# Linear-attention time mixing followed by a top-two mixture-of-experts layer

A Trainium2 kernel in raw Bass, and a series of changes to it. Each change is traced through the code, then its result is given.

Phase A takes 4096 tokens in 16 steps of 256. Each step works on several pipeline stages at once: `front` is step `s`, `att` is `s - 1`, `post` is `s - 2` and `send` is `s - 3`. Every engine runs its own instruction stream, and `At.wait` turns a step number into a semaphore count, so `wait(eng, sem, GPS, g + 1)` asks for eight increments per finished step plus those of the current one. Eight PSUM tensors of one 2 KiB bank each hold projections, scores, sums and transposes; TensorE writes them, and VectorE and ScalarE read them. Phase B then runs the eight experts over the dispatched rows.

## The inputs

The reference program's inputs, by name, type and shape:

~~~text
L0_attn_x: float32 [4, 1024, 256]
L0_attn_time_maa_k: float32 [1, 1, 256]
L0_attn_time_maa_v: float32 [1, 1, 256]
L0_attn_time_maa_r: float32 [1, 1, 256]
L0_attn_time_maa_g: float32 [1, 1, 256]
L0_attn_time_decay: float32 [16, 1]
L0_attn_time_faaaa: float32 [16, 1]
L0_attn_Wr: float32 [256, 256]
L0_attn_Wk: float32 [256, 256]
L0_attn_Wv: float32 [256, 256]
L0_attn_Wg: float32 [256, 256]
L0_attn_Wo: float32 [256, 256]
L0_attn_ln_w: float32 [256]
L0_attn_ln_b: float32 [256]
L0_ffn_gate_w: float32 [8, 256]
L0_ffn_w1: float32 [8, 256, 896]
L0_ffn_w2: float32 [8, 896, 256]
L0_ffn_w3: float32 [8, 256, 896]
~~~

## The kernel

This version passes the check below. Parts that the changes do not touch are left out, as marked.

~~~python
from contextlib import ExitStack
import numpy as np
import concourse.bass as bass
from concourse import mybir
F32 = mybir.dt.float32
F32R = mybir.dt.float32r
I32 = mybir.dt.int32
U32 = mybir.dt.uint32
ALU = mybir.AluOpType
ACT = mybir.ActivationFunctionType
AX_X = mybir.AxisListType.X
P = 128
B, T, C = 4, 1024, 256
NTOK = B * T
H = 16
N = C // H
KT = C // P
Q = P
TPS = 2
W = TPS * Q
STEPS = NTOK // W
SPB = T // W
HG = 4
NG = H // HG
GPS = TPS * NG
HPB = H // KT
LN_EPS = 1e-5
GN_EPS = 1e-5 * 64
E = 8
F = 896
FT = F // P
CAP = T * 2 // E * 5 // 4
SLOTS = B * CAP
ST = SLOTS // P
ROW = C + E + 1
DROP = 1.0e6
WP = 4
NW = KT * F
WPC = NW // WP
RING = 4
CHUNKS = [(0, 2), (2, 4), (6, 4)]
NCH = len(CHUNKS)
REST = CHUNKS[0][1]
COMMON = ST - REST
class At:
    alone = {}
    def __init__(self, const, reg=None, least=0):
        self.const, self.reg, self.least = const, reg, least
    def __sub__(self, k):
        return At(self.const - k, self.reg, self.least)
    def __add__(self, k):
        return At(self.const + k, self.reg, self.least)
    def count(self, per=1, more=0):
        v = per * self.const + more
        return v if self.reg is None else self.reg * per + v
    def wait(self, eng, sem, per=1, more=0):
        v = self.count(per, more)
        if self.reg is None:
            if v > 0:
                eng.wait_ge(sem, v)
        else:
            assert per * (self.least + self.const) + more > 0
            eng.wait_ge(sem, v)
            if eng in At.alone:
                eng.sem_inc(At.alone[eng], 1)
    def valid(self, n):
        return self.reg is not None or 0 <= self.const < n
class Chain:
    def __init__(self, eng, sem):
        self.eng, self.sem, self.n = eng, sem, 0
    def add(self, ins):
        self.n += 1
        ins.then_inc(self.sem, 1)
    def sync(self):
        self.eng.wait_ge(self.sem, self.n)
    def link(self, ins):
        self.add(ins)
        self.sync()
    def reset(self):
        if self.n:
            self.sync()
            self.eng.sem_inc(self.sem, -self.n)
            self.n = 0
def build(nc, x, maa, decay_row, decay_ch, u_row, wrT, wkT, wvT, wgT, woT, lnw, lnb, gateT, w1, w2, w3, out):
    disp = nc.dram_tensor("disp", [E * SLOTS, ROW], F32).ap()
    persist = ExitStack()
    with persist:
        def tensors(ctx):
            def sb(name, shape, dt=F32):
                return ctx.enter_context(nc.sbuf_tensor(name, shape, dt))
            def ps(name, shape):
                return ctx.enter_context(nc.psum_tensor(name, shape, F32))
            return sb, ps
        sems = {}
        def sem(name):
            if name not in sems:
                sems[name] = persist.enter_context(nc.semaphore(name))
            return sems[name]
# ... lines 99 to 113 left out
def expert_views(w1, w3, w2):
    return [w1.rearrange("e (k p) f -> e p k f", p=P), w3.rearrange("e (k p) f -> e p k f", p=P),
            w2.rearrange("e (j p) c -> e p j c", p=P) if w2 is not None else None]
def phase_a(nc, sb, ps, ctx, sem, ident, x, maa, decay_row, decay_ch, u_row, weights, lnw, lnb, gateT, disp, out,
# ... lines 118 to 122 left out
    WV, WO = w_in_sb[2], w_in_sb[4]
# ... lines 124 to 154 left out
    EH = ST // 2
# ... lines 156 to 208 left out
    slot_i = [sb(f"slot_i{k}", [P, 2, TPS], I32) for k in range(2)]
    mixt = sb("mixt", [P, KT, W])
    pX = ps("pX", [P, KT, W])
    pO = ps("pO", [P, 512])
    pK = ps("pK", [P, 512])
    pA = ps("pA", [P, KT, W])
    pB = ps("pB", [P, KT, W])
    pS = [ps(f"pS{k}", [P, HG, Q]) for k in range(2)]
    pY = ps("pY", [P, KT, W])
    p_sums = pX[:, 0, 0:TPS * H].rearrange("p (t h) -> p t h", t=TPS)
    pO_tok = pO[:, :].rearrange("p (t c) -> p t c", t=TPS)
    pO_ch = pO[:, :].rearrange("p (k w) -> p k w", k=KT)
    pK_tok = pK[:, :].rearrange("p (t c) -> p t c", t=TPS)
    p_logit = pS[1][:, 0, 0:TPS * E].rearrange("p (t e) -> p t e", t=TPS)
    p_count = pS[0][:, 0, 0:TPS * E].rearrange("p (t e) -> p t e", t=TPS)
    p_total = pS[0][:, 0, TPS * E:(TPS + 1) * E]
    pA_tok = pA[:, :, :].rearrange("p a b -> p (a b)").rearrange("p (t c) -> p t c", t=TPS)
    p_kv = pA[:, :, :].rearrange("p a b -> p (a b)").rearrange("p (t k c) -> p t k c", t=TPS, k=KT)
    x_in = sem("x_in")
# ... lines 228 to 232 left out
    diff_ready = sem("diff_ready")
    mixed_ready, hi_ready, mix_ready = [[sem(f"{n}{k}") for k in range(4)] for n in ("mixed_ready", "hi_ready", "mix_ready")]
    w_hi_ready, w_lo_ready = sem("w_hi_ready"), sem("w_lo_ready")
    proj_done = [sem(f"proj_done{k}") for k in range(4)]
    rT_ready, kT_ready, v_ready, gT_ready = sem("rT_ready"), sem("kT_ready"), sem("v_ready"), sem("gT_ready")
    heads_ready, rdec_ready = sem("heads_ready"), sem("rdec_ready")
    kt_done, kdec_ready, kv_done, state_ready = sem("kt_done"), sem("kdec_ready"), sem("kv_done"), sem("state_ready")
    att_done, attm_ready, intra_done = sem("att_done"), sem("attm_ready"), sem("intra_done")
    ysq_ready, ssum_done, gvar_ready, yn_ready = sem("ysq_ready"), sem("ssum_done"), sem("gvar_ready"), sem("yn_ready")
    y_ready, grstd_ready, spread_done = sem("y_ready"), sem("grstd_ready"), sem("spread_done")
# ... lines 243 to 251 left out
    NCONST, NLATE = 1 + 4, 1 + 4
# ... lines 253 to 266 left out
    with nc.Block() as block:
        @block.sync
        def _(sp):
            sp.dma_start(x_ring[:, 0], x_view[0]).then_inc(x_in, 16)
            sp.dma_start(maa_sb[:], maa).then_inc(const_in, 16)
            for k in range(5):
                sp.dma_start(w_in_sb[k], weights[k].rearrange("(k p) c -> p k c", p=P)).then_inc(const_in if k < 4 else late_in, 16)
            for dst, src in ((gate_sb, gateT.rearrange("(k p) e -> p k e", p=P)), (lnw_sb, lnw), (lnb_sb, lnb), (u_sb, u_row)):
                sp.dma_start(dst[:], src).then_inc(late_in, 16)
# ... lines 276 to 284 left out
            def step(s):
                front, post = s, s - 2
                if post.valid(STEPS):
                    post.wait(sp, x1_ready, 1, 1)
                    post.wait(sp, x1_out, 16)
                    q = post.count()
                    dst = out_view[q] if post.reg is None else out_view[bass.ds(q, 1)].rearrange("o p t c -> p (o t) c")
                    sp.dma_start(dst, x1[post.const % 2][:]).then_inc(x1_out, 16)
                    new = post + RING
                    if new.valid(STEPS):
                        q = new.count()
                        src = x_view[q] if new.reg is None else x_view[bass.ds(q, 1)].rearrange("o p t c -> p (o t) c")
                        sp.dma_start(x_ring[:, new.const % RING], src).then_inc(x_in, 16)
                if front.valid(STEPS):
                    front.wait(sp, rT_ready, 1, 1)
                    front.wait(sp, att_done, GPS)
                    if front.const == 0 and front.reg is None:
                        sp.wait_ge(set_pool, 2)
                    for h in range(HPB):
                        sp.dma_start(r_heads[h * N:(h + 1) * N, :, h, :], rT[h * N:(h + 1) * N, :, :]).then_inc(heads_ready, 16)
            def first_weights():
                sp.wait_ge(empty_out, 16 * 2 * E)
# ... lines 307 to 313 left out
        def _(pool):
# ... lines 315 to 358 left out
            def step(s):
# ... lines 360 to 374 left out
                if front.valid(STEPS):
# ... lines 376 to 380 left out
                    chain.sync()
                    nc.gpsimd.tensor_tensor(mixt[:], mixt[:], xT[front.const % 2][:, :, 1:], ALU.add).then_inc(mixed_ready[3], 1)
                if post.valid(STEPS):
                    post.wait(pool, stat2_ready, 1, 1)
# ... lines 385 to 390 left out
                if front.valid(STEPS):
                    front.wait(pool, hi_ready[3], 1, 1)
                    nc.gpsimd.tensor_tensor(mix_lo[3][:], mixt[:], mix_hi[3][:].bitcast(F32), ALU.subtract).then_inc(mix_ready[3], 1)
                    front.wait(pool, intra_done, GPS)
                    front.wait(pool, rT_ready, 1, 1)
                    nc.gpsimd.tensor_tensor(
                        r_dec[:].rearrange("p k (t i) -> p k t i", i=Q), rT[:].rearrange("p k (t i) -> p k t i", i=Q),
                        rdecay[:].unsqueeze(2).to_broadcast([P, KT, TPS, Q]), ALU.mult).then_inc(rdec_ready, 1)
                if send.valid(STEPS) and s.const != STEPS:
                    scatter(send)
                if s.reg is None and s.const == STEPS:
                    for m in range(2):
                        for q in range(WP):
# ... lines 404 to 412 left out
        def _(act):
# ... lines 414 to 418 left out
            act.wait_ge(set_dve, 1)
            for h in range(H):
                nc.scalar.activation(dmask[:, h, :], lag[:], ACT.Exp, scale=lam_row[:, h:h + 1])
            for k in range(KT):
                nc.scalar.activation(rdecay[:, k, :], colf[:], ACT.Exp, scale=lam_ch[:, k:k + 1])
            nc.scalar.activation(kdecay[:], lam_row[:], ACT.Exp, scale=rest[:, 0:1])
            nc.scalar.activation(sdecay[:], lam_ch[:], ACT.Exp, scale=float(Q)).then_inc(set_act, 1)
            def step(s):
                nxt, front, att, post, send = s + 1, s, s - 1, s - 2, s - 3
                if front.valid(STEPS):
                    front.wait(act, xt_done, 1, 1)
                    front.wait(act, mixed_ready[2])
                    front.wait(act, mixed_ready[3])
                    nc.scalar.copy(xT[front.const % 2][:, :, 1:], pX[:]).then_inc(xT_ready, 1)
                if send.valid(STEPS):
                    send.wait(act, lsub_ready, 1, 1)
                    nc.scalar.activation(lexp[:], lsub[:], ACT.Exp).then_inc(lexp_ready, 1)
                if nxt.valid(STEPS):
                    nxt.wait(act, rstd1_ready, 1, 1)
                    nxt.wait(act, xt_done)
                    xa = x_ring[:, nxt.const % RING]
                    for t in range(TPS):
                        ins = nc.scalar.activation(xn[:, t, :], xa[:, t, :], ACT.Identity,
                                                   scale=rstd1[:, t:t + 1], bias=shift1[:, t:t + 1])
                    ins.then_inc(xn_ready, 1)
                if front.valid(STEPS):
                    for k in (0, 1, 3, 2):
                        front.wait(act, mixed_ready[k], 1, 1)
                        front.wait(act, proj_done[k])
                        nc.scalar.copy(mix_hi[k][:], mixt[:] if k == 3 else mixed[k % 2][:]).then_inc(hi_ready[k], 1)
                if post.valid(STEPS):
                    post.wait(act, rstd2_ready, 1, 1)
                    post.wait(act, sent[post.const % 2], 16 * TPS, -16 * TPS * (post.const % 2))
                    post.wait(act, x2t_done, 1, -1)
                    for t in range(TPS):
                        ins = nc.scalar.activation(row[post.const % 2][:, t, 0:C], x1[post.const % 2][:, t, :], ACT.Identity,
                                                   scale=rstd2[:, t:t + 1], bias=shift2[:, t:t + 1])
                    ins.then_inc(xn2_ready, 1)
                if att.valid(STEPS):
                    att.wait(act, intra_done, GPS, GPS)
                    att.wait(act, ssum_done)
                    nc.scalar.activation(ysq[:], pY[:], ACT.Square).then_inc(ysq_ready, 1)
                    att.wait(act, z_ready)
                    nc.scalar.copy(yn[:], pY[:]).then_inc(y_ready, 1)
                if front.valid(STEPS):
                    front.wait(act, proj_done[0], 1, 1)
                    front.wait(act, heads_ready, 16 * HPB)
                    front.wait(act, rdec_ready)
                    nc.scalar.copy(rT[:], pA[:]).then_inc(rT_ready, 1)
                if att.valid(STEPS):
                    att.wait(act, gvar_ready, 1, 1)
                    att.wait(act, spread_done)
                    nc.scalar.activation(grstd[:].rearrange("p t (h n) -> p (t h) n", n=N),
                                         gvar[:].unsqueeze(2).to_broadcast([P, TPS * H, N]), ACT.Sqrt).then_inc(grstd_ready, 1)
                if front.valid(STEPS):
                    front.wait(act, proj_done[1], 1, 1)
                    front.wait(act, att_done, GPS)
                    nc.scalar.copy(kT[:], pB[:]).then_inc(kT_ready, 1)
                if post.valid(STEPS):
                    post.wait(act, x2t_done, 1, 1)
                    post.wait(act, logit_done)
                    nc.scalar.copy(x2T[:], pO_ch).then_inc(x2T_ready, 1)
                if front.valid(STEPS):
                    front.wait(act, proj_done[2], 1, 1)
                    front.wait(act, intra_done, GPS)
                    nc.scalar.copy(v_pad[:, :, :, 0:4:3, :].rearrange("p t m a n -> p (t m) a n"),
                                   pA_tok.rearrange("p t (m a n) -> p (t m) a n", a=2, n=N)).then_inc(v_ready, 1)
                    front.wait(act, proj_done[3], 1, 1)
                    front.wait(act, zg_ready, 1, -1)
                    nc.scalar.activation(gT[front.const % 2][:], pB[:], ACT.Gelu).then_inc(gT_ready, 1)
# ... lines 489 to 496 left out
            def first_high():
                for m in range(2):
                    act.wait_ge(w_in[m], 16)
                    for q in range(WP):
                        cut = slice(q * WPC, (q + 1) * WPC)
                        nc.scalar.copy(whi[m][:, cut], wraw[m][:, cut]).then_inc(whi_ready, 1)
            def weights_high():
                act.wait_ge(const_in, 16 * NCONST)
                for k in range(4):
                    if k == 2:
                        act.wait_ge(set_dve, 2)
                    nc.scalar.copy(w_hi[k][:], w_in_sb[k]).then_inc(w_hi_ready, 1)
            walk(act, step, {0: weights_high, STEPS: first_high})
        @block.vector
        def _(dve):
# ... lines 512 to 546 left out
            def ln_stats(src, stats, mv):
                for t in range(TPS):
                    chain.add(nc.vector.bn_stats(stats[:, t, :], src[:, t, :]))
                chain.sync()
            def mixing(s, k):
                if k == 2:
                    s.wait(dve, mix_ready[0], 1, 1)
                else:
                    s.wait(dve, mix_ready[2 if k == 0 else 1])
                for c in range(KT):
                    ins = nc.vector.scalar_tensor_tensor(mixed[k % 2][:, c, :], diff[:, c, :], maa_sb[:, k, c:c + 1],
                                                         xT[s.const % 2][:, c, 1:], ALU.mult, ALU.add)
                ins.then_inc(mixed_ready[k], 1)
            def mixing_lo(s, k):
                s.wait(dve, hi_ready[k], 1, 1)
                nc.vector.tensor_tensor(mix_lo[k][:], mixed[k % 2][:], mix_hi[k][:].bitcast(F32), ALU.subtract).then_inc(mix_ready[k], 1)
            def step(s):
                nxt, front, att, post, send = s + 1, s, s - 1, s - 2, s - 3
                par_f, par_p, par_s = front.const % 2, post.const % 2, send.const % 2
                def mask_scores(g):
                    att.wait(dve, att_done, GPS, g + 1)
                    att.wait(dve, intra_done, GPS, g - 3)
                    q = g % NG
                    nc.vector.tensor_tensor(attm[g % 4][:], pS[g % 2][:], dmask[:, q * HG:(q + 1) * HG, :],
                                            ALU.mult).then_inc(attm_ready, 1)
                def next_state(c):
                    last = c == TPS - 1
                    old, new = state[c], state[(c + 1) % 2]
                    if last and att.const % SPB == SPB - 1:
                        nc.vector.memset(new[:], 0.0).then_inc(state_ready, 1)
                        return
                    att.wait(dve, kv_done, 1, 1)
                    att.wait(dve, state_ready, TPS, c)
                    chain.link(nc.vector.tensor_tensor(kvm[:], p_kv[:, c], blockdiag[:].unsqueeze(1).to_broadcast([P, KT, P]), ALU.mult))
                    for k in range(KT):
                        ins = nc.vector.scalar_tensor_tensor(new[:, k, :], old[:, k, :], sdecay[:, k:k + 1], kvm[:, k, :],
                                                             ALU.mult, ALU.add)
                    ins.then_inc(state_ready, 1)
                def route():
                    send.wait(dve, lexp_ready, 1, 1)
                    prob = row[par_s][:, :, C:C + E]
                    chain.link(nc.vector.reduce_sum(lsum[:], lexp[:], axis=AX_X))
                    chain.link(nc.vector.reciprocal(lrec[:], lsum[:]))
                    ts = send.count(TPS)
                    src = tok[:, ts:ts + TPS] if send.reg is None else tok[:, bass.ds(ts, TPS)]
                    chain.add(nc.vector.tensor_copy(row[par_s][:, :, ROW - 1].bitcast(I32), src))
                    chain.link(nc.vector.tensor_tensor(prob, lexp[:], lrec[:].unsqueeze(2).to_broadcast([P, TPS, E]), ALU.mult))
                    for t in range(TPS):
                        chain.add(nc.vector.max(top[:, t, :], prob[:, t, :]))
                    chain.sync()
                    for t in range(TPS):
                        chain.add(nc.vector.max_index(topi[:, t, :], top[:, t, :], prob[:, t, :]))
                    chain.sync()
                    chain.link(nc.vector.tensor_copy(topf[:], topi[:, :, 0:2]))
                    for k in range(2):
                        chain.add(nc.vector.tensor_tensor(hot[par_s][k][:], iota_e[:].unsqueeze(1).to_broadcast([P, TPS, E]),
                                                          topf[:, :, k:k + 1].to_broadcast([P, TPS, E]), ALU.is_equal))
                    chain.sync()
                    send.wait(dve, count_done)
                    chain.link(nc.vector.tensor_tensor(took[par_s][:], hot[par_s][0][:], hot[par_s][1][:], ALU.add))
                    chain.link(nc.vector.tensor_tensor(before[par_s][:, 1, :], before[par_s][:, 0, :], took[par_s][:, 0, :], ALU.add))
                    nc.vector.tensor_tensor(before[par_s][:, 2, :], before[par_s][:, 1, :], took[par_s][:, 1, :],
                                            ALU.add).then_inc(took_ready, 1)
                    following = before[1 - par_s][:, 0, :]
                    if send.const % SPB == SPB - 1:
                        chain.add(nc.vector.memset(following, 0.0))
                    else:
                        send.wait(dve, took_ready, 1, 1)
                        chain.add(nc.vector.tensor_copy(following, before[par_s][:, 2, :]))
                def slots():
                    send.wait(dve, count_done, 1, 1)
                    chain.add(nc.vector.tensor_scalar(over[:], p_count, float(CAP), DROP, ALU.is_gt, ALU.mult))
                    chain.link(nc.vector.tensor_tensor(slotf[:], p_count, base[:].unsqueeze(1).to_broadcast([P, TPS, E]), ALU.add))
                    if send.const % SPB == SPB - 1:
                        chain.link(nc.vector.scalar_tensor_tensor(base[:], p_total, float(CAP), base[:], ALU.min, ALU.add))
                    chain.link(nc.vector.tensor_tensor(slotf[:], slotf[:], over[:], ALU.add))
                    for k in range(2):
                        chain.add(nc.vector.tensor_tensor(pick[k][:], slotf[:], hot[par_s][k][:], ALU.mult))
                    chain.sync()
                    for k in range(2):
                        chain.add(nc.vector.reduce_sum(slot_k[:, k, :], pick[k][:], axis=AX_X))
                    chain.sync()
                    nc.vector.tensor_copy(slot_i[par_s][:], slot_k[:]).then_inc(slot_ready, 1)
                a, f, o, r = att.valid(STEPS), front.valid(STEPS), post.valid(STEPS), send.valid(STEPS)
                if r:
                    send.wait(dve, logit_done, 1, 1)
                    chain.link(nc.vector.reduce_max(lmax[:], p_logit, axis=AX_X))
                    nc.vector.tensor_tensor(lsub[:], p_logit, lmax[:].unsqueeze(2).to_broadcast([P, TPS, E]),
                                            ALU.subtract).then_inc(lsub_ready, 1)
                    if not (a or f):
                        route()
                        slots()
                if nxt.valid(STEPS):
                    if nxt.reg is None and nxt.const < RING:
                        dve.wait_ge(x_in, 32 if nxt.const else 16)
                    else:
                        nxt.wait(dve, x_in, 16, 16 * (2 - RING + 1))
                    xa = x_ring[:, nxt.const % RING]
                    nxt.wait(dve, rstd1_ready)
                    for t in range(TPS):
                        chain.add(nc.vector.bn_stats(st1[:, t, :], xa[:, t, :]))
# ... lines 648 to 651 left out
                if a:
                    mask_scores(0)
                    next_state(0)
                    mask_scores(1)
                if f:
                    xt = xT[par_f]
                    if front.const % SPB == 0:
                        chain.add(nc.vector.memset(xt[:, :, 0:1], 0.0))
                    else:
                        chain.add(nc.vector.tensor_copy(xt[:, :, 0:1], xT[1 - par_f][:, :, W:W + 1]))
                    front.wait(dve, xT_ready, 1, 1)
                    front.wait(dve, mixed_ready[3])
                    chain.sync()
                    nc.vector.tensor_tensor(diff[:], xt[:, :, 0:W], xt[:, :, 1:], ALU.subtract).then_inc(diff_ready, 1)
# ... lines 666 to 670 left out
                if a:
                    mask_scores(3)
                if a:
                    next_state(1)
                if f:
                    mixing(front, 1)
                if a:
                    mask_scores(4)
                if f:
                    mixing_lo(front, 0)
# ... lines 681 to 686 left out
                if a:
                    mask_scores(5)
                if o:
                    post.wait(dve, x1_ready, 1, 1)
                    post.wait(dve, rstd2_ready)
                    ln_stats(x1[par_p], st2, mv2)
                    for t in range(TPS):
                        ins = nc.vector.bn_aggr(mv2[:, t, :], st2[:, t, :])
                    ins.then_inc(stat2_ready, 1)
                if a:
                    mask_scores(6)
                if f:
                    mixing_lo(front, 1)
                if f:
                    mixing(front, 2)
                if a:
                    mask_scores(7)
                if f:
                    mixing_lo(front, 2)
                if r and (a or f):
                    route()
                if a:
                    att.wait(dve, ssum_done, 1, 1)
                    att.wait(dve, grstd_ready)
                    chain.link(nc.vector.tensor_scalar(gvar[:], pX[:, 0, 0:TPS * H], 1.0 / N, GN_EPS, ALU.mult, ALU.add))
                    nc.vector.reciprocal(gvar[:], gvar[:]).then_inc(gvar_ready, 1)
                if a:
                    att.wait(dve, spread_done, 1, 1)
                    att.wait(dve, y_ready, 1, 1)
                    nc.vector.tensor_tensor(yn[:], yn[:], pX[:], ALU.mult).then_inc(yn_ready, 1)
                if f and s.reg is None and s.const == 0:
                    bonus()
                if f:
                    front.wait(dve, kt_done, 1, 1)
                    front.wait(dve, kv_done)
                    nc.vector.tensor_tensor(k_dec[:].rearrange("p t (h n) -> p t h n", n=N),
                                            pK_tok.rearrange("p t (h n) -> p t h n", n=N),
                                            kdecay[:].unsqueeze(1).unsqueeze(3).to_broadcast([P, TPS, H, N]),
                                            ALU.mult).then_inc(kdec_ready, 1)
                if r and (a or f):
                    slots()
                chain.reset()
            walk(dve, step, {0: center_v, 2: lambda: dve.wait_ge(set_pool, 4)})
            nc.vector.tensor_tensor(taken[:], base[:], base0[:], ALU.subtract).then_inc(taken_ready, 1)
            dve.wait_ge(taken_ready, 1)
        @block.tensor
        def _(pe):
            pe.wait_ge(set_pool, 1)
            def project(s, k, dst):
                s.wait(pe, mix_ready[k], 1, 1)
                for m in range(KT):
                    for c in range(KT):
# ... lines 739 to 741 left out
                        ins = nc.tensor.matmul(dst[:, m, :], w_lo[k][:, c, cut], mix_hi[k][:, c, :], start=False, stop=(c == KT - 1))
                ins.then_inc(proj_done[k], 1)
            def v_block(t, c):
                return v_pad[:, t, c * HPB // 2:(c + 1) * HPB // 2, 0:4:3, :]
            def group_norm(att, front):
# ... lines 747 to 755 left out
                ins.then_inc(ssum_done, 1)
            def spread(att):
                att.wait(pe, grstd_ready, 1, 1)
                for t in range(TPS):
                    for k in range(KT):
                        ins = nc.tensor.transpose(pX[:, k, t * Q:(t + 1) * Q], grstd[:, t, k * P:(k + 1) * P], ident[:])
                ins.then_inc(spread_done, 1)
            def step(s):
                front, att, post, send = s, s - 1, s - 2, s - 3
                def count(send):
                    if send.valid(STEPS):
                        send.wait(pe, took_ready, 1, 1)
                        if att.valid(STEPS):
                            att.wait(pe, attm_ready, GPS, GPS)
                        send.wait(pe, slot_ready)
                        r = send.const % 2
                        cnt = pS[0][:, 0, 0:TPS * E]
                        nc.tensor.matmul(pS[0][:, 0, 0:(TPS + 1) * E], ones[:], before[r][:].rearrange("p t e -> p (t e)"), start=True, stop=False)
                        nc.tensor.matmul(cnt, tri[:], took[r][:].rearrange("p t e -> p (t e)"), start=False, stop=True).then_inc(count_done, 1)
                if s.reg is None and s.const == 1:
                    pe.wait_ge(late_in, 16 * NLATE)
# ... lines 777 to 779 left out
                if front.valid(STEPS):
# ... lines 781 to 783 left out
                    for t in range(TPS):
                        for c in range(KT):
                            ins = nc.tensor.transpose(pX[:, c, t * Q:(t + 1) * Q], xn[:, t, c * P:(c + 1) * P], ident[:])
                    ins.then_inc(xt_done, 1)
                if att.valid(STEPS):
                    att.wait(pe, kdec_ready, 1, 1)
                    att.wait(pe, v_ready, 1, 1)
                    for t in range(TPS):
                        for c in range(KT):
                            ins = nc.tensor.matmul(p_kv[:, t, c, :], k_dec[:, t, c * P:(c + 1) * P], v_block(t, c),
                                                   start=True, stop=True)
                    ins.then_inc(kv_done, 1)
# ... lines 796 to 798 left out
                    att.wait(pe, heads_ready, 16 * HPB, 16 * HPB)
                    def across(t):
                        att.wait(pe, state_ready, TPS, t)
                        for c in range(KT):
                            nc.tensor.matmul(pY[:, c, t * Q:(t + 1) * Q], state[t][:, c, :], r_dec[:, c, t * Q:(t + 1) * Q],
                                             start=(t == 0 and c == 0), stop=False, skip_group_check=True)
                    def scores(g):
                        t, q = divmod(g, NG)
                        c, h = divmod(q * HG, HPB)
                        att.wait(pe, attm_ready, GPS, g - 1)
                        if g == 0 and send.valid(STEPS):
                            send.wait(pe, slot_ready)
                        if g == 1 and send.valid(STEPS):
                            send.wait(pe, lsub_ready, 1, 1)
                        nc.tensor.matmul(pS[g % 2][:], kT[:, c, t * Q:(t + 1) * Q], r_heads[:, c, h:h + HG, t * Q:(t + 1) * Q],
                                         start=True, stop=True).then_inc(att_done, 1)
                    def within(g):
                        t, q = divmod(g, NG)
                        att.wait(pe, attm_ready, GPS, g + 1)
                        for h in range(HG):
                            c, pos = divmod(q * HG + h, HPB)
                            ins = nc.tensor.matmul(pY[pos // 2 * 2 * N:(pos // 2 + 1) * 2 * N, c, t * Q:(t + 1) * Q],
                                                   v_pad[:, t, (q * HG + h) // 2, pos % 2 * 2:(pos % 2 + 1) * 2, :].rearrange("p a n -> p (a n)"),
                                                   attm[g % 4][:, h, :], start=False, stop=(g == GPS - 1 and h == HG - 1), skip_group_check=True)
                        ins.then_inc(intra_done, 1)
                    across(0)
                    scores(0)
                    for g in range(1, NG + 1):
                        scores(g)
                        within(g - 1)
                if post.valid(STEPS):
                    post.wait(pe, zg_ready, 1, 1)
                    post.wait(pe, x2T_ready)
                    for t in range(TPS):
                        for c in range(KT):
                            ins = nc.tensor.matmul(pO_tok[:, t, :], zg[:, c, t * Q:(t + 1) * Q], WO[:, c, :],
                                                   start=(c == 0), stop=(c == KT - 1))
                    ins.then_inc(wo_done, 1)
                    if not att.valid(STEPS):
                        count(send)
                if att.valid(STEPS):
                    across(1)
                    for g in range(NG + 1, GPS):
                        scores(g)
                        within(g - 1)
                    within(GPS - 1)
                if front.valid(STEPS):
                    if front.reg is None and front.const == 0:
                        pe.wait_ge(const_in, 16 * NCONST)
                        pe.wait_ge(w_lo_ready, 4)
                    front.wait(pe, state_ready, TPS)
                    project(front, 0, pA)
                if att.valid(STEPS):
                    group_norm(att, front)
                if front.valid(STEPS):
                    front.wait(pe, gT_ready)
                    project(front, 1, pB)
                if post.valid(STEPS):
                    post.wait(pe, xn2_ready, 1, 1)
                    for t in range(TPS):
                        for c in range(KT):
                            ins = nc.tensor.transpose(pO_ch[:, c, t * Q:(t + 1) * Q], row[post.const % 2][:, t, c * P:(c + 1) * P], ident[:])
                    ins.then_inc(x2t_done, 1)
                if att.valid(STEPS):
                    spread(att)
                    count(send)
                if front.valid(STEPS):
                    front.wait(pe, mix_ready[2], 1, 1)
                    front.wait(pe, rT_ready, 1, 1)
                    for t in range(TPS):
                        for c in range(KT):
                            cut = slice(t * Q, (t + 1) * Q)
                            nc.tensor.matmul(pA_tok[:, t, :], mix_hi[2][:, c, cut], w_hi[2][:, c, :], start=(c == 0), stop=False)
                            nc.tensor.matmul(pA_tok[:, t, :], mix_hi[2][:, c, cut], w_lo[2][:, c, :], start=False, stop=False)
                            ins = nc.tensor.matmul(pA_tok[:, t, :], mix_lo[2][:, c, cut], w_hi[2][:, c, :], start=False, stop=(c == KT - 1))
                    ins.then_inc(proj_done[2], 1)
                    front.wait(pe, kT_ready, 1, 1)
                    front.wait(pe, kdec_ready)
                    for t in range(TPS):
                        for c in range(KT):
                            ins = nc.tensor.transpose(pK_tok[:, t, c * P:(c + 1) * P], kT[:, c, t * Q:(t + 1) * Q], ident[:])
                    ins.then_inc(kt_done, 1)
                    project(front, 3, pB)
                if post.valid(STEPS):
                    post.wait(pe, x2T_ready, 1, 1)
                    if att.valid(STEPS):
                        att.wait(pe, attm_ready, GPS, GPS)
                    for t in range(TPS):
                        for c in range(KT):
                            ins = nc.tensor.matmul(p_logit[:, t, :], x2T[:, c, t * Q:(t + 1) * Q], gate_sb[:, c, :],
                                                   start=(c == 0), stop=(c == KT - 1))
                    ins.then_inc(logit_done, 1)
            walk(pe, step)
def phase_b(nc, sb, ps, ctx, sem, ident, whi, wlo, wraw, w1, w2, w3, taken, disp, out):
    CW = max(n for _, n in CHUNKS) * P
# ... lines 894 to 902 left out
    NY = 4
# ... lines 904 to 917 left out
    HPE = NCH * FT
    TB = 2 * NCH - 1
    rows_view = disp.rearrange("(e t p) c -> e p t c", e=E, p=P)
    w_view = expert_views(w1, w3, w2)
    def row_of(view, e):
        i = e.count()
        return view[i] if e.reg is None else view[bass.ds(i, 1)].squeeze(0)
    def pair(e):
        u = e.const % 2
        return e - u, u
# ... lines 928 to 934 left out
    def pass_over(eng, e, *signals):
        for s, at, per, by in signals:
            e.wait(eng, s, per, at)
            eng.sem_inc(s, by)
# ... lines 939 to 953 left out
    ROW_LOADS = [CHUNKS[1], CHUNKS[2], CHUNKS[0]]
    BANKS = list(banks())
    assert len(BANKS) == TB
    LAST_BANK = [max(i for i, b in enumerate(BANKS) if b[0] == c) for c in range(NCH)]
# ... lines 958 to 968 left out
    with nc.Block() as block:
# ... lines 970 to 985 left out
            def step(e):
                nxt = e + 1
                if nxt.valid(E):
                    for m in range(2):
                        load_weights(nxt, m)
                    load_rows(nxt)
                    load_weights(nxt, 2)
# ... lines 993 to 1014 left out
            def step(e):
                if (e + 1).valid(E):
                    for m in range(3):
                        split_lo(e + 1, m)
                added_before(pool, e, 0)
                u = pair(e)[1]
                def add(t):
                    j = ST * u + t
                    e.wait(pool, ysb_ready, ST, t + 1)
                    pool.wait_ge(rows_in[0], 16)
                    nc.gpsimd.indirect_dma_start(
                        out, bass.IndirectOffsetOnAxis(ap=index[e.const % 2][:, t:t + 1], axis=0),
                        ysb[j % NY][:], None, compute_op=ALU.add).then_inc(added[j % NY], 16)
                for t in range(ST):
                    add(t)
                    if t == ST - 3 and (e + 1).valid(E):
                        keep_index(e + 1)
# ... lines 1032 to 1034 left out
        def _(act):
            def split_hi(e, m, q):
# ... lines 1037 to 1041 left out
                else:
                    e.wait(act, ffn_done, ST, -ST)
                nc.scalar.copy(whi[e.const % 2][m][:, cut], wraw[(3 * u + m) % 2][:, cut]).then_inc(whi_ready, 1)
            def turn_hi(e, i):
                u = e.const % 2
                src, cut = bank_of(i, TB * u + i)
                e.wait(act, turned, TB, i + 1)
                nc.scalar.copy(xh[cut], src).then_inc(xh_ready, 1)
            def gate(e, c, f):
                k = (pair(e)[1] * HPE + c * FT + f) % 2
# ... lines 1052 to 1055 left out
            def hidden_hi(e, c, f):
# ... lines 1057 to 1060 left out
                if f == 0:
                    free_hidden(act, e, c)
                nc.scalar.copy(hh[(u * NCH + c) % 2][:, f, 0:w], hid[k][:, 0:w]).then_inc(hh_ready, 1)
            def scale_out(e, t):
                j = ST * pair(e)[1] + t
# ... lines 1066 to 1079 left out
            def scale_chunk(e, c):
                t0, n = CHUNKS[c]
                for t in range(t0, t0 + n):
                    scale_out(e, t)
# ... lines 1084 to 1088 left out
            def step(e):
                nxt = e + 1
                more = nxt.valid(E)
                pieces = [(m, q) for m in range(3) for q in range(WP)] if more else []
                def hidden_rest():
                    turn_hi(e, TB - 1)
                    hidden(e, 0, [])
                where_taken(act, e, hidden_rest, lambda: pass_over(
                    act, e, (xh_ready, TB - 1, TB, 1), (gated_ready, 0, HPE, FT), (hh_ready, 0, HPE, FT)))
                hidden(e, 1, pieces)
                where_taken(act, e, lambda: scale_chunk(e, 0), lambda: pass_over(act, e, (ysb_ready, 0, ST, REST)))
                hidden(e, 2, pieces)
                assert not pieces
                scale_chunk(e, 1)
                t0, n = CHUNKS[2]
                todo = list(range(TB - 1)) if more else []
                for t in range(t0, t0 + n):
                    if todo:
                        turn_hi(nxt, todo.pop(0))
                    scale_out(e, t)
                assert not todo
# ... lines 1110 to 1117 left out
            def turn_lo(e, i):
                src, cut = bank_of(i, TB * (e.const % 2) + i)
                e.wait(dve, xh_ready, TB, i + 1)
                nc.vector.tensor_tensor(xl[cut], src, xh[cut].bitcast(F32), ALU.subtract).then_inc(xl_ready, 1)
# ... lines 1122 to 1155 left out
            def step(e):
                nxt = e + 1
                more = nxt.valid(E)
                def hidden_rest():
                    turn_lo(e, TB - 1)
                    hidden(e, 0)
                where_taken(dve, e, hidden_rest, lambda: pass_over(
                    dve, e, (xl_ready, TB - 1, TB, 1), (hid_ready, 0, HPE, FT), (hl_ready, 0, HPE, FT)))
                hidden(e, 1)
                hidden(e, 2)
                if more:
                    for i in range(TB - 1):
                        turn_lo(nxt, i)
                    keep_weight(nxt)
# ... lines 1170 to 1217 left out
            def down_chunk(e, c):
                t0, n = CHUNKS[c]
                for t in range(t0, t0 + n):
                    down(e, t)
            for i in range(TB - 1):
                turn(At(0), i)
            def step(e):
                nxt = e + 1
                def up_rest():
                    turn(e, TB - 1)
                    up(e, 0)
                where_taken(pe, e, up_rest, lambda: pass_over(pe, e, (turned, TB - 1, TB, 1), (h_done, 0, HPE, FT)))
                up(e, 1)
                where_taken(pe, e, lambda: down_chunk(e, 0), lambda: pass_over(pe, e, (ffn_done, 0, ST, REST)))
                up(e, 2)
                down_chunk(e, 1)
                t0, n = CHUNKS[2]
                todo = list(range(TB - 1)) if nxt.valid(E) else []
                for t in range(t0, t0 + n):
                    if todo:
                        turn(nxt, todo.pop(0))
                    down(e, t)
                assert not todo
            run(pe, step)
def kernel(**inputs):
# ... lines 1243 to 1245 left out
    def by_channel(v):
        return v.reshape(KT, P).T
# ... lines 1248 to 1262 left out
    args = [nc.dram_tensor(k, v.shape, mybir.dt.from_np(v.dtype), kind="ExternalInput").ap() for k, v in arrays.items()]
    args.append(nc.dram_tensor("out", [NTOK + SLOTS, C], F32, kind="ExternalOutput").ap())
# ... lines 1265 to 1268 left out
~~~

## The check

Each version is built for the chip and then run in the instruction-level simulator with its race detector on. The run must end, and the outputs must be finite and agree with the reference within bounds. A version can fail by a data race (a PSUM bank conflict among them), a semaphore race, a deadlock, NaN or inf, wrong values, a read of memory that it has not written, or a refusal by the build. The simulator fills memory that was never written with NaN and refuses most reads of bytes that still belong to an earlier tile.

## Change 1, to the kernel above

~~~diff
--- before.py
+++ after.py
@@ -425,6 +425,10 @@
             nc.scalar.activation(sdecay[:], lam_ch[:], ACT.Exp, scale=float(Q)).then_inc(set_act, 1)
             def step(s):
                 nxt, front, att, post, send = s + 1, s, s - 1, s - 2, s - 3
+                def mixing_hi(front, k):
+                    front.wait(act, mixed_ready[k], 1, 1)
+                    front.wait(act, proj_done[k])
+                    nc.scalar.copy(mix_hi[k][:], mixt[:] if k == 3 else mixed[k % 2][:]).then_inc(hi_ready[k], 1)
                 if front.valid(STEPS):
                     front.wait(act, xt_done, 1, 1)
                     front.wait(act, mixed_ready[2])
@@ -442,10 +446,8 @@
                                                    scale=rstd1[:, t:t + 1], bias=shift1[:, t:t + 1])
                     ins.then_inc(xn_ready, 1)
                 if front.valid(STEPS):
-                    for k in (0, 1, 3, 2):
-                        front.wait(act, mixed_ready[k], 1, 1)
-                        front.wait(act, proj_done[k])
-                        nc.scalar.copy(mix_hi[k][:], mixt[:] if k == 3 else mixed[k % 2][:]).then_inc(hi_ready[k], 1)
+                    for k in (0, 1, 3):
+                        mixing_hi(front, k)
                 if post.valid(STEPS):
                     post.wait(act, rstd2_ready, 1, 1)
                     post.wait(act, sent[post.const % 2], 16 * TPS, -16 * TPS * (post.const % 2))
@@ -460,6 +462,8 @@
                     nc.scalar.activation(ysq[:], pY[:], ACT.Square).then_inc(ysq_ready, 1)
                     att.wait(act, z_ready)
                     nc.scalar.copy(yn[:], pY[:]).then_inc(y_ready, 1)
+                if front.valid(STEPS):
+                    mixing_hi(front, 2)
                 if front.valid(STEPS):
                     front.wait(act, proj_done[0], 1, 1)
                     front.wait(act, heads_ready, 16 * HPB)
@@ -699,17 +703,15 @@
                     mixing_lo(front, 1)
                 if f:
                     mixing(front, 2)
-                if a:
-                    mask_scores(7)
                 if f:
                     mixing_lo(front, 2)
-                if r and (a or f):
-                    route()
                 if a:
                     att.wait(dve, ssum_done, 1, 1)
                     att.wait(dve, grstd_ready)
                     chain.link(nc.vector.tensor_scalar(gvar[:], pX[:, 0, 0:TPS * H], 1.0 / N, GN_EPS, ALU.mult, ALU.add))
                     nc.vector.reciprocal(gvar[:], gvar[:]).then_inc(gvar_ready, 1)
+                if r and (a or f):
+                    route()
                 if a:
                     att.wait(dve, spread_done, 1, 1)
                     att.wait(dve, y_ready, 1, 1)
@@ -859,9 +861,6 @@
                         for c in range(KT):
                             ins = nc.tensor.transpose(pO_ch[:, c, t * Q:(t + 1) * Q], row[post.const % 2][:, t, c * P:(c + 1) * P], ident[:])
                     ins.then_inc(x2t_done, 1)
-                if att.valid(STEPS):
-                    spread(att)
-                    count(send)
                 if front.valid(STEPS):
                     front.wait(pe, mix_ready[2], 1, 1)
                     front.wait(pe, rT_ready, 1, 1)
@@ -872,6 +871,10 @@
                             nc.tensor.matmul(pA_tok[:, t, :], mix_hi[2][:, c, cut], w_lo[2][:, c, :], start=False, stop=False)
                             ins = nc.tensor.matmul(pA_tok[:, t, :], mix_lo[2][:, c, cut], w_hi[2][:, c, :], start=False, stop=(c == KT - 1))
                     ins.then_inc(proj_done[2], 1)
+                if att.valid(STEPS):
+                    count(send)
+                    spread(att)
+                if front.valid(STEPS):
                     front.wait(pe, kT_ready, 1, 1)
                     front.wait(pe, kdec_ready)
                     for t in range(TPS):
~~~

On ScalarE the `mix_hi[2]` copy moves after the `yn` copy; on VectorE `mask_scores(7)` leaves the step and `route()` follows the `gvar` reciprocal; on TensorE `count` and `spread` follow the value projection. Two things are to be checked: whether `took_ready` can rise before `count` without anything TensorE issues later, and whether `attm_ready` rises as often per step as `within(GPS - 1)` waits for.

`route()` raises `took_ready` with its write of `before[par_s][:, 2, :]`. It awaits `lexp_ready` at `send` + 1, which follows the `lsub` subtraction at the top of VectorE's step, and `count_done` at `send`, which an earlier step's `count` completes. In its new place it also follows `ssum_done`, and TensorE issues `group_norm` before `count`. Nothing that TensorE issues after `count` is needed there.

Each `mask_scores` call adds one to `attm_ready`, and a step's groups are numbered 0 to 7. The diff removes the call for group 7 and adds none, so a step adds seven. `within(GPS - 1)` still runs `att.wait(pe, attm_ready, GPS, g + 1)`. In step 1 `att` is 0: it awaits 8 and the count stops at 7.

TensorE halts there with `intra_done` at 7. ScalarE needs 8 before `ysq`, so it never reaches `mixing_hi(front, 2)`, and `hi_ready[2]` stays at 1 from step 0. VectorE, at `mixing_lo(front, 2)`, awaits 2. VectorE waits for ScalarE, ScalarE for TensorE, TensorE for VectorE: a deadlock.

Verdict: it deadlocks.

Result: the version deadlocked.

~~~text
DeadlockException: Deadlock detected!
simulate(): machine quiescent with 26 timeline(s) still parked — deadlock:
  Core 0: DVE waits for ACT, ACT waits for PE, PE waits for DVE.
  The program has branches, so an instruction said to be still to come may never run.
  Core 0: DVE is stuck at I-1477 (TensorTensor, kernel.py:566): hi_ready2 (Sem122) is 1 and must be >= 2. ACT I-894 (TensorCopy, kernel.py:431) would add 1
~~~

## Change 2, to the kernel above

~~~diff
--- before.py
+++ after.py
@@ -425,6 +425,10 @@
             nc.scalar.activation(sdecay[:], lam_ch[:], ACT.Exp, scale=float(Q)).then_inc(set_act, 1)
             def step(s):
                 nxt, front, att, post, send = s + 1, s, s - 1, s - 2, s - 3
+                def mixing_hi(front, k):
+                    front.wait(act, mixed_ready[k], 1, 1)
+                    front.wait(act, proj_done[k])
+                    nc.scalar.copy(mix_hi[k][:], mixt[:] if k == 3 else mixed[k % 2][:]).then_inc(hi_ready[k], 1)
                 if front.valid(STEPS):
                     front.wait(act, xt_done, 1, 1)
                     front.wait(act, mixed_ready[2])
@@ -442,10 +446,8 @@
                                                    scale=rstd1[:, t:t + 1], bias=shift1[:, t:t + 1])
                     ins.then_inc(xn_ready, 1)
                 if front.valid(STEPS):
-                    for k in (0, 1, 3, 2):
-                        front.wait(act, mixed_ready[k], 1, 1)
-                        front.wait(act, proj_done[k])
-                        nc.scalar.copy(mix_hi[k][:], mixt[:] if k == 3 else mixed[k % 2][:]).then_inc(hi_ready[k], 1)
+                    for k in (0, 1, 3):
+                        mixing_hi(front, k)
                 if post.valid(STEPS):
                     post.wait(act, rstd2_ready, 1, 1)
                     post.wait(act, sent[post.const % 2], 16 * TPS, -16 * TPS * (post.const % 2))
@@ -460,6 +462,8 @@
                     nc.scalar.activation(ysq[:], pY[:], ACT.Square).then_inc(ysq_ready, 1)
                     att.wait(act, z_ready)
                     nc.scalar.copy(yn[:], pY[:]).then_inc(y_ready, 1)
+                if front.valid(STEPS):
+                    mixing_hi(front, 2)
                 if front.valid(STEPS):
                     front.wait(act, proj_done[0], 1, 1)
                     front.wait(act, heads_ready, 16 * HPB)
@@ -695,21 +699,21 @@
                     ins.then_inc(stat2_ready, 1)
                 if a:
                     mask_scores(6)
+                if a:
+                    mask_scores(7)
                 if f:
                     mixing_lo(front, 1)
                 if f:
                     mixing(front, 2)
-                if a:
-                    mask_scores(7)
                 if f:
                     mixing_lo(front, 2)
-                if r and (a or f):
-                    route()
                 if a:
                     att.wait(dve, ssum_done, 1, 1)
                     att.wait(dve, grstd_ready)
                     chain.link(nc.vector.tensor_scalar(gvar[:], pX[:, 0, 0:TPS * H], 1.0 / N, GN_EPS, ALU.mult, ALU.add))
                     nc.vector.reciprocal(gvar[:], gvar[:]).then_inc(gvar_ready, 1)
+                if r and (a or f):
+                    route()
                 if a:
                     att.wait(dve, spread_done, 1, 1)
                     att.wait(dve, y_ready, 1, 1)
@@ -859,9 +863,6 @@
                         for c in range(KT):
                             ins = nc.tensor.transpose(pO_ch[:, c, t * Q:(t + 1) * Q], row[post.const % 2][:, t, c * P:(c + 1) * P], ident[:])
                     ins.then_inc(x2t_done, 1)
-                if att.valid(STEPS):
-                    spread(att)
-                    count(send)
                 if front.valid(STEPS):
                     front.wait(pe, mix_ready[2], 1, 1)
                     front.wait(pe, rT_ready, 1, 1)
@@ -872,6 +873,10 @@
                             nc.tensor.matmul(pA_tok[:, t, :], mix_hi[2][:, c, cut], w_lo[2][:, c, :], start=False, stop=False)
                             ins = nc.tensor.matmul(pA_tok[:, t, :], mix_lo[2][:, c, cut], w_hi[2][:, c, :], start=False, stop=(c == KT - 1))
                     ins.then_inc(proj_done[2], 1)
+                if att.valid(STEPS):
+                    count(send)
+                    spread(att)
+                if front.valid(STEPS):
                     front.wait(pe, kT_ready, 1, 1)
                     front.wait(pe, kdec_ready)
                     for t in range(TPS):
~~~

`mixing_hi(front, 2)` moves after the `yn` copy, `mask_scores(7)` ahead of `mixing_lo(front, 1)`, `route()` after the `gvar` reciprocal, and `count` then `spread` after the value projection. Two things are to be checked: whether everything ScalarE awaits before raising `hi_ready[2]` can happen before VectorE reaches `mixing_lo(front, 2)`, and whether `took_ready` and `grstd_ready` can rise without anything TensorE issues after `count` and `spread`.

Ahead of `hi_ready[2]` ScalarE awaits, among others, `rstd2_ready`, `intra_done` at 8·`att` + 8 and `mixed_ready[2]`; its `ssum_done`, `x2t_done` and `proj_done` counts belong to earlier steps. `mixing(front, 2)` precedes `mixing_lo(front, 2)` on VectorE, and so do `stat2_ready` and `mask_scores(7)`. That mask awaits `att_done` at 8·`att` + 8, so once it passes, TensorE has issued `scores(7)`. Only `within(6)` and `within(7)` remain, and the `attm_ready` counts they need come from masks 6 and 7. ScalarE can therefore raise `hi_ready[2]`.

`route()` awaits `lexp_ready` of its own `send` and `count_done` at `send`, from an earlier `count`. The `gvar` work before it awaits `ssum_done`, from `group_norm`, issued ahead of the value projection. ScalarE computes `grstd` after `gvar_ready`, the `rT` copy and `spread_done` at `att`, an earlier step's. The value projection awaits `mix_ready[2]`, raised before `gvar`, and `rT_ready`, raised before `grstd`. None of these needs the `kT` transposes, `project(front, 3)` or the logits, so TensorE passes `count` and `spread`.

Verdict: it passes the check.

Result: the version passed the check.

## Change 3, on top of change 2

~~~diff
--- before.py
+++ after.py
@@ -863,6 +863,9 @@
                         for c in range(KT):
                             ins = nc.tensor.transpose(pO_ch[:, c, t * Q:(t + 1) * Q], row[post.const % 2][:, t, c * P:(c + 1) * P], ident[:])
                     ins.then_inc(x2t_done, 1)
+                if att.valid(STEPS):
+                    spread(att)
+                    count(send)
                 if front.valid(STEPS):
                     front.wait(pe, mix_ready[2], 1, 1)
                     front.wait(pe, rT_ready, 1, 1)
~~~

TensorE gains a `spread(att)` and `count(send)` call ahead of the value projection, beside the pair that already follows it. Two things are to be checked: whether `spread_done` and `count_done` rise once per step as their waiters count, and whether every write of `pX` by `spread` and of `pS[0]` by `count` is ordered against VectorE's reads for `yn` and in `slots()`.

`spread` issues four transposes into `pX` and adds one to `spread_done` with the last. With two calls in TensorE's step it adds two, while VectorE's `att.wait(dve, spread_done, 1, 1)` counts one per step. In step 1 `att` is 0 and the wait asks for 1, which the first call alone supplies. `count` does nothing in that step, because `send` is -2; from `send` 0 on it would double `count_done` and rewrite `pS[0]` beside `slots()` in the same way.

`nc.vector.tensor_tensor(yn[:], yn[:], pX[:], ALU.mult)` reads all of `pX`, one bank, after `spread_done` and `y_ready` reach 1. TensorE meanwhile passes the value projection, whose `mix_ready[2]` and `rT_ready` are raised before that read. The second `spread` awaits `grstd_ready` at 1, already met by the first.

No wait puts the second call's writes after VectorE's read, or the read after those writes. They touch one bank in every quadrant; the Trainium skill's page "PSUM — Partial Sum Buffer" says such overlap is a collision whether the two touch the same bytes or disjoint columns. This is a data race on `pX`, met in step 1 before `count` is active.

Verdict: it fails with a data race.

Result: the version failed with a data race.

~~~text
PsumBankConflict: PSUM bank conflict (core 0): DVE READ(pX) and the earlier PE WRITE(pX) both use PSUM bank 0, partitions 0-31, and nothing orders them: the earlier instruction is PE instruction #156 and engine DVE is only synchronized with PE instructions through #140. Two engines may not access one 2048-byte PSUM bank within the same 32-partition quadrant at the same time, reads included and whether or not their bytes overlap (here partitions 0-127 on PE and 0-127 on DVE): the bank is one single-ported RAM per partition and the hardware does not arbitrate. On trn2 the NEFF runs to completion and NRT reports TRAINIUM_NC_ERROR_TYPE_PSUM_COLLISION (NRT_EXEC_COMPLETED_WITH_ERR, code 1004), a colliding read can return corrupted data and a colliding Activation or DVE write is mostly dropped; measured for every pairing of a PE write, an Activation read or write and a DVE read or write in one block, clean across quadrants and across banks. Order the two with a semaphore wait, or put them on different banks. (neuron-cc's scheduler fences such pairs, in a pass concourse does not run; Tile serializes the accesses to each PSUM bank.)
[cut]
~~~

## Change 4, on top of change 2

~~~diff
--- before.py
+++ after.py
@@ -462,8 +462,6 @@
                     nc.scalar.activation(ysq[:], pY[:], ACT.Square).then_inc(ysq_ready, 1)
                     att.wait(act, z_ready)
                     nc.scalar.copy(yn[:], pY[:]).then_inc(y_ready, 1)
-                if front.valid(STEPS):
-                    mixing_hi(front, 2)
                 if front.valid(STEPS):
                     front.wait(act, proj_done[0], 1, 1)
                     front.wait(act, heads_ready, 16 * HPB)
~~~

The call `mixing_hi(front, 2)` after the `yn` copy is taken out of ScalarE's step. Two things are to be checked: whether `hi_ready[2]` rises once per step for the wait in `mixing_lo(front, 2)`, and whether `mix_hi[2]` holds the current step's values when TensorE's value projection reads it.

`mixing_hi(front, k)` holds the copy that writes `mix_hi[k]` and adds one to `hi_ready[k]`. The remaining calls come from `for k in (0, 1, 3)`; the call with 2, which supplied one increment per step in the version it starts from, is gone. `mixing_lo(front, 2)` still begins with `s.wait(dve, hi_ready[k], 1, 1)`. In step 0 it asks for 1 and the count is 0, so VectorE stops there.

`mix_hi[2]` loses its write along with the increment. The value projection would read it, but `front.wait(pe, mix_ready[2], 1, 1)` stands in front of those matmuls, and `mix_ready[2]` is raised by the subtraction in `mixing_lo(front, 2)`, where VectorE is held. The unwritten tile is a second fault that is never reached.

The halt then spreads. TensorE awaits `mix_ready[2]` at 1 and has 0, so it never raises `proj_done[2]`. ScalarE gets through the `rT` and `kT` copies and stops before the `v_pad` copy, which needs `proj_done[2]` at 1. The root is an increment that is never issued, so the three engines stay parked: a deadlock in step 0.

Verdict: it deadlocks.

Result: the version deadlocked.

~~~text
DeadlockException: Deadlock detected!
simulate(): machine quiescent with 9 timeline(s) still parked — deadlock:
  The program has branches, so an instruction said to be still to come may never run.
  Core 0: DVE is stuck at I-1372 (TensorTensor, kernel.py:564): hi_ready2 (Sem122) is 0 and must be >= 1. Nothing found on this core adds to it.
  Core 0: PL is stuck at I-347 (EventSemaphore, just before kernel.py:370): stat1_ready (Sem110) is 2 and must be >= 3. DVE I-1405 (BNStatsAggregate, kernel.py:652) would add 1, but comes 28 instructions after I-1372, where DVE is stuck; 6 more instructions would add to it.
  Core 0: PE is stuck at I-2590 (EventSemaphore, just before kernel.py:870): mix_ready2 (Sem126) is 0 and must be >= 1. DVE I-1372 (TensorTensor, kernel.py:564) would add 1, but DVE is stuck at it; 7 more instructions would add to it.
[cut]
~~~

## Change 5, on top of change 2

~~~diff
--- before.py
+++ after.py
@@ -215,6 +215,8 @@
     pB = ps("pB", [P, KT, W])
     pS = [ps(f"pS{k}", [P, HG, Q]) for k in range(2)]
     pY = ps("pY", [P, KT, W])
+    SB = 3
+    p_score = [pS[0][:], pS[1][:], pK[:, :].rearrange("p (h i) -> p h i", h=HG)]
     p_sums = pX[:, 0, 0:TPS * H].rearrange("p (t h) -> p t h", t=TPS)
     pO_tok = pO[:, :].rearrange("p (t c) -> p t c", t=TPS)
     pO_ch = pO[:, :].rearrange("p (k w) -> p k w", k=KT)
@@ -571,12 +573,13 @@
                     att.wait(dve, att_done, GPS, g + 1)
                     att.wait(dve, intra_done, GPS, g - 3)
                     q = g % NG
-                    nc.vector.tensor_tensor(attm[g % 4][:], pS[g % 2][:], dmask[:, q * HG:(q + 1) * HG, :],
+                    nc.vector.tensor_tensor(attm[g % 4][:], p_score[g % SB], dmask[:, q * HG:(q + 1) * HG, :],
                                             ALU.mult).then_inc(attm_ready, 1)
                 def next_state(c):
                     last = c == TPS - 1
                     old, new = state[c], state[(c + 1) % 2]
                     if last and att.const % SPB == SPB - 1:
+                        att.wait(dve, state_ready, TPS, c)
                         nc.vector.memset(new[:], 0.0).then_inc(state_ready, 1)
                         return
                     att.wait(dve, kv_done, 1, 1)
@@ -639,7 +642,8 @@
                                             ALU.subtract).then_inc(lsub_ready, 1)
                     if not (a or f):
                         route()
-                        slots()
+                        if not o:
+                            slots()
                 if nxt.valid(STEPS):
                     if nxt.reg is None and nxt.const < RING:
                         dve.wait_ge(x_in, 32 if nxt.const else 16)
@@ -697,6 +701,8 @@
                     for t in range(TPS):
                         ins = nc.vector.bn_aggr(mv2[:, t, :], st2[:, t, :])
                     ins.then_inc(stat2_ready, 1)
+                    if r and not (a or f):
+                        slots()
                 if a:
                     mask_scores(6)
                 if a:
@@ -705,6 +711,8 @@
                     mixing_lo(front, 1)
                 if f:
                     mixing(front, 2)
+                if r and (a or f):
+                    route()
                 if f:
                     mixing_lo(front, 2)
                 if a:
@@ -712,8 +720,6 @@
                     att.wait(dve, grstd_ready)
                     chain.link(nc.vector.tensor_scalar(gvar[:], pX[:, 0, 0:TPS * H], 1.0 / N, GN_EPS, ALU.mult, ALU.add))
                     nc.vector.reciprocal(gvar[:], gvar[:]).then_inc(gvar_ready, 1)
-                if r and (a or f):
-                    route()
                 if a:
                     att.wait(dve, spread_done, 1, 1)
                     att.wait(dve, y_ready, 1, 1)
@@ -809,12 +815,12 @@
                     def scores(g):
                         t, q = divmod(g, NG)
                         c, h = divmod(q * HG, HPB)
-                        att.wait(pe, attm_ready, GPS, g - 1)
+                        att.wait(pe, attm_ready, GPS, g - SB + 1)
                         if g == 0 and send.valid(STEPS):
                             send.wait(pe, slot_ready)
                         if g == 1 and send.valid(STEPS):
                             send.wait(pe, lsub_ready, 1, 1)
-                        nc.tensor.matmul(pS[g % 2][:], kT[:, c, t * Q:(t + 1) * Q], r_heads[:, c, h:h + HG, t * Q:(t + 1) * Q],
+                        nc.tensor.matmul(p_score[g % SB], kT[:, c, t * Q:(t + 1) * Q], r_heads[:, c, h:h + HG, t * Q:(t + 1) * Q],
                                          start=True, stop=True).then_inc(att_done, 1)
                     def within(g):
                         t, q = divmod(g, NG)
@@ -825,11 +831,13 @@
                                                    v_pad[:, t, (q * HG + h) // 2, pos % 2 * 2:(pos % 2 + 1) * 2, :].rearrange("p a n -> p (a n)"),
                                                    attm[g % 4][:, h, :], start=False, stop=(g == GPS - 1 and h == HG - 1), skip_group_check=True)
                         ins.then_inc(intra_done, 1)
+                    LEAD = SB - 1
                     across(0)
-                    scores(0)
-                    for g in range(1, NG + 1):
+                    for g in range(LEAD):
                         scores(g)
-                        within(g - 1)
+                    for g in range(LEAD, NG + 1):
+                        scores(g)
+                        within(g - LEAD)
                 if post.valid(STEPS):
                     post.wait(pe, zg_ready, 1, 1)
                     post.wait(pe, x2T_ready)
@@ -844,8 +852,9 @@
                     across(1)
                     for g in range(NG + 1, GPS):
                         scores(g)
-                        within(g - 1)
-                    within(GPS - 1)
+                        within(g - LEAD)
+                    for g in range(GPS - LEAD, GPS):
+                        within(g)
                 if front.valid(STEPS):
                     if front.reg is None and front.const == 0:
                         pe.wait_ge(const_in, 16 * NCONST)
@@ -863,6 +872,9 @@
                         for c in range(KT):
                             ins = nc.tensor.transpose(pO_ch[:, c, t * Q:(t + 1) * Q], row[post.const % 2][:, t, c * P:(c + 1) * P], ident[:])
                     ins.then_inc(x2t_done, 1)
+                if att.valid(STEPS):
+                    spread(att)
+                    count(send)
                 if front.valid(STEPS):
                     front.wait(pe, mix_ready[2], 1, 1)
                     front.wait(pe, rT_ready, 1, 1)
@@ -873,10 +885,6 @@
                             nc.tensor.matmul(pA_tok[:, t, :], mix_hi[2][:, c, cut], w_lo[2][:, c, :], start=False, stop=False)
                             ins = nc.tensor.matmul(pA_tok[:, t, :], mix_lo[2][:, c, cut], w_hi[2][:, c, :], start=False, stop=(c == KT - 1))
                     ins.then_inc(proj_done[2], 1)
-                if att.valid(STEPS):
-                    count(send)
-                    spread(att)
-                if front.valid(STEPS):
                     front.wait(pe, kT_ready, 1, 1)
                     front.wait(pe, kdec_ready)
                     for t in range(TPS):
~~~

Scores rotate over three banks, the third being `pK`; `within` trails `scores` by two groups, and `route()`, the tail's `slots()`, `spread` and `count` change place. Two things are to be checked: whether each write of `pK` by `scores` or the `kT` transposes follows the last read of its previous contents, and whether the waits among `scores`, `mask_scores` and `within` form no cycle with `LEAD` at two.

`p_score[g % SB]` is `pK` for groups 2 and 5. VectorE's `k_dec` product reads `pK_tok` and raises `kdec_ready`; TensorE awaits it at `att` + 1 before the `p_kv` matmuls, hence before `scores(2)`. `scores(5)` awaits `attm_ready` at 8·`att` + 3, the mask of group 2. The `kT` transposes follow `within(7)`, which awaits all eight masks. Every write follows the last read.

`mask_scores(g)` awaits `scores(g)` and, for its `attm` slot, `within(g - 4)`, which TensorE issues before `scores(g - 1)`. `scores(g)` awaits mask `g - 3`, and so does the `within(g - 3)` issued ahead of it. Traced through each `within` to the masks and `scores` alone, every dependence apart from a mask's wait on its own `scores` leads to a lower group, so no cycle forms.

`scores(3)` now awaits only mask 0, so the `memset` of `state[0]` carries its own wait: `state_ready` at 2·`att` + 1, after `next_state(0)` has read `state[0]`. `took_ready` and `grstd_ready` need no value projection, so `spread` and `count` can precede it. In the tail `route()` still comes first, and `count(send)` precedes the `x2t_done` transposes, so the later `slots()` is served.

Verdict: it passes the check.

Result: the version passed the check.

## Change 6, on top of change 2

~~~diff
--- before.py
+++ after.py
@@ -215,6 +215,8 @@
     pB = ps("pB", [P, KT, W])
     pS = [ps(f"pS{k}", [P, HG, Q]) for k in range(2)]
     pY = ps("pY", [P, KT, W])
+    SB = 3
+    p_score = [pS[0][:], pS[1][:], pK[:, :].rearrange("p (h i) -> p h i", h=HG)]
     p_sums = pX[:, 0, 0:TPS * H].rearrange("p (t h) -> p t h", t=TPS)
     pO_tok = pO[:, :].rearrange("p (t c) -> p t c", t=TPS)
     pO_ch = pO[:, :].rearrange("p (k w) -> p k w", k=KT)
@@ -571,12 +573,13 @@
                     att.wait(dve, att_done, GPS, g + 1)
                     att.wait(dve, intra_done, GPS, g - 3)
                     q = g % NG
-                    nc.vector.tensor_tensor(attm[g % 4][:], pS[g % 2][:], dmask[:, q * HG:(q + 1) * HG, :],
+                    nc.vector.tensor_tensor(attm[g % 4][:], p_score[g % SB], dmask[:, q * HG:(q + 1) * HG, :],
                                             ALU.mult).then_inc(attm_ready, 1)
                 def next_state(c):
                     last = c == TPS - 1
                     old, new = state[c], state[(c + 1) % 2]
                     if last and att.const % SPB == SPB - 1:
+                        att.wait(dve, state_ready, TPS, c)
                         nc.vector.memset(new[:], 0.0).then_inc(state_ready, 1)
                         return
                     att.wait(dve, kv_done, 1, 1)
@@ -639,7 +642,8 @@
                                             ALU.subtract).then_inc(lsub_ready, 1)
                     if not (a or f):
                         route()
-                        slots()
+                        if not o:
+                            slots()
                 if nxt.valid(STEPS):
                     if nxt.reg is None and nxt.const < RING:
                         dve.wait_ge(x_in, 32 if nxt.const else 16)
@@ -697,6 +701,8 @@
                     for t in range(TPS):
                         ins = nc.vector.bn_aggr(mv2[:, t, :], st2[:, t, :])
                     ins.then_inc(stat2_ready, 1)
+                    if r and not (a or f):
+                        slots()
                 if a:
                     mask_scores(6)
                 if a:
@@ -705,6 +711,8 @@
                     mixing_lo(front, 1)
                 if f:
                     mixing(front, 2)
+                if r and (a or f):
+                    route()
                 if f:
                     mixing_lo(front, 2)
                 if a:
@@ -712,8 +720,6 @@
                     att.wait(dve, grstd_ready)
                     chain.link(nc.vector.tensor_scalar(gvar[:], pX[:, 0, 0:TPS * H], 1.0 / N, GN_EPS, ALU.mult, ALU.add))
                     nc.vector.reciprocal(gvar[:], gvar[:]).then_inc(gvar_ready, 1)
-                if r and (a or f):
-                    route()
                 if a:
                     att.wait(dve, spread_done, 1, 1)
                     att.wait(dve, y_ready, 1, 1)
@@ -809,12 +815,12 @@
                     def scores(g):
                         t, q = divmod(g, NG)
                         c, h = divmod(q * HG, HPB)
-                        att.wait(pe, attm_ready, GPS, g - 1)
+                        att.wait(pe, attm_ready, GPS, g - SB + 1)
                         if g == 0 and send.valid(STEPS):
                             send.wait(pe, slot_ready)
                         if g == 1 and send.valid(STEPS):
                             send.wait(pe, lsub_ready, 1, 1)
-                        nc.tensor.matmul(pS[g % 2][:], kT[:, c, t * Q:(t + 1) * Q], r_heads[:, c, h:h + HG, t * Q:(t + 1) * Q],
+                        nc.tensor.matmul(p_score[g % SB], kT[:, c, t * Q:(t + 1) * Q], r_heads[:, c, h:h + HG, t * Q:(t + 1) * Q],
                                          start=True, stop=True).then_inc(att_done, 1)
                     def within(g):
                         t, q = divmod(g, NG)
@@ -879,6 +885,8 @@
                 if front.valid(STEPS):
                     front.wait(pe, kT_ready, 1, 1)
                     front.wait(pe, kdec_ready)
+                    if att.valid(STEPS):
+                        att.wait(pe, attm_ready, GPS, GPS)
                     for t in range(TPS):
                         for c in range(KT):
                             ins = nc.tensor.transpose(pK_tok[:, t, c * P:(c + 1) * P], kT[:, c, t * Q:(t + 1) * Q], ident[:])
~~~

Scores rotate over three banks, the third being `pK`, with `within` still one group behind; `route()` moves ahead of `mixing_lo(front, 2)`, and the `kT` transposes gain an `attm_ready` wait. Two things are to be checked: whether `scores` overwrites `pK` only after VectorE has read `pK_tok` into `k_dec`, and whether `route()` can finish without anything that depends on `mix_ready[2]` in the same step.

`pK` is the score bank of groups 2 and 5. In step `s` VectorE reads `pK_tok` into `k_dec` and raises `kdec_ready` to `s` + 1. In the next step `att` equals that `s`, and TensorE runs `att.wait(pe, kdec_ready, 1, 1)` before the `p_kv` matmuls and so before `scores(2)`. `scores(5)` awaits 8·`att` + 3, the mask of group 2. The `kT` transposes await 8·`att` + 8, past the masks of both groups. `scores(0)` has the looser count 8·`att` - 2, but the preceding step's `within(7)` already awaited 8·`att`. No bank is overwritten before its read.

`route()` awaits `lexp_ready` at `send` + 1 and `count_done` at `send`. In ScalarE's step `lexp` follows only the `xT` copy and `lsub_ready`, raised at the top of VectorE's step; that copy awaits `mixed_ready[2]` at `front`, an earlier step's count. `count_done` at `send` comes from an earlier step's `count`. The value projection, which needs this step's `mix_ready[2]`, supplies neither. `route()` finishes, `mixing_lo(front, 2)` follows, and TensorE's later `count` finds `took_ready` raised.

Verdict: it passes the check.

Result: the version passed the check.

## Change 7, on top of change 5

~~~diff
--- before.py
+++ after.py
@@ -872,9 +872,6 @@
                         for c in range(KT):
                             ins = nc.tensor.transpose(pO_ch[:, c, t * Q:(t + 1) * Q], row[post.const % 2][:, t, c * P:(c + 1) * P], ident[:])
                     ins.then_inc(x2t_done, 1)
-                if att.valid(STEPS):
-                    spread(att)
-                    count(send)
                 if front.valid(STEPS):
                     front.wait(pe, mix_ready[2], 1, 1)
                     front.wait(pe, rT_ready, 1, 1)
@@ -885,8 +882,14 @@
                             nc.tensor.matmul(pA_tok[:, t, :], mix_hi[2][:, c, cut], w_lo[2][:, c, :], start=False, stop=False)
                             ins = nc.tensor.matmul(pA_tok[:, t, :], mix_lo[2][:, c, cut], w_hi[2][:, c, :], start=False, stop=(c == KT - 1))
                     ins.then_inc(proj_done[2], 1)
+                if att.valid(STEPS):
+                    count(send)
+                    spread(att)
+                if front.valid(STEPS):
                     front.wait(pe, kT_ready, 1, 1)
                     front.wait(pe, kdec_ready)
+                    if att.valid(STEPS):
+                        att.wait(pe, attm_ready, GPS, GPS)
                     for t in range(TPS):
                         for c in range(KT):
                             ins = nc.tensor.transpose(pK_tok[:, t, c * P:(c + 1) * P], kT[:, c, t * Q:(t + 1) * Q], ident[:])
~~~

On TensorE `spread` and `count` move from before the value projection to after it, with `count` first, and the `kT` transposes gain a wait on `attm_ready`. Two things are to be checked: whether `took_ready`, `grstd_ready` and `mix_ready[2]` can all rise in the order TensorE now awaits them, and whether the `attm_ready` count awaited before the `pK_tok` writes covers every `mask_scores` read of `pK`.

TensorE now awaits `mix_ready[2]` and `rT_ready` for the value projection, then `took_ready` at `send` + 1, then `grstd_ready` at `att` + 1. On VectorE `route()` raises `took_ready` first, then `mixing_lo(front, 2)` raises `mix_ready[2]`, then `gvar` follows. `mixing_lo(front, 2)` needs `hi_ready[2]`, which ScalarE raises after `intra_done` at 8·`att` + 8; `within(7)` is long issued. `gvar` needs `ssum_done`, from `group_norm`, also issued earlier. ScalarE then copies `rT` from `project(front, 0)` and computes `grstd`. `route()` awaits `lexp_ready`, raised early in ScalarE's step, and `count_done` at `send`, an earlier step's. All four counts rise from work ahead of TensorE's waits.

`attm_ready` gains one per `mask_scores` call, eight per step. `pK` serves the groups with `g % SB` equal to 2, that is 2 and 5, whose masks bring the count to 8·`att` + 3 and 8·`att` + 6. The transposes await 8·`att` + 8, so both reads are complete. In step 0 `att` is invalid and no `scores` has used `pK`. The other direction holds too: `scores(2)` follows `kdec_ready` at `att` + 1, raised by VectorE's read of `pK_tok`.

Verdict: it passes the check.

Result: the version passed the check.
